# A change to a kernel

A Trainium2 kernel in raw Bass for eight cores. Each change is traced through the code before it is run; then its result is given, and at the end why.

## The inputs

From the reference program:

~~~python
kernel_name = 'mk_recurrent_d1_jaxref_1024_19e06c'
def setup_inputs(seed: int = 0):
    np.random.seed(seed)
    _w = jnp.asarray
    def _L0_attn_setup():
        import jax, jax.numpy as jnp
        import numpy as np
        EMBED_DIM = 1024
        NUM_HEADS = 16
        CONTEXT = 250
        MAX_PERIOD = 10000.0
        HEAD_DIM = EMBED_DIM // NUM_HEADS
        def _apply_rope(q, k):
            B, H, T, D = q.shape
            ds = jnp.arange(D // 2, dtype=jnp.float32)
            freqs = jnp.exp(ds * (-np.log(MAX_PERIOD) * 2.0 / D))
            ts = jnp.arange(T, dtype=jnp.float32)
            ang = ts[:, None] * freqs[None, :]
            cos = jnp.cos(ang)
            sin = jnp.sin(ang)
            def rot(x):
                xr = x.reshape(B, H, T, D // 2, 2)
                xa, xb = (xr[..., 0], xr[..., 1])
                ya = xa * cos - xb * sin
                yb = xa * sin + xb * cos
                return jnp.stack([ya, yb], axis=-1).reshape(B, H, T, D)
            return (rot(q), rot(k))
        key = jax.random.key(seed)
        k1, k2, k3 = jax.random.split(key, 3)
        B, T = (2, 2048)
        query = jax.random.normal(k1, (B, T, EMBED_DIM), jnp.float32)
        in_proj_w = jax.random.normal(k2, (3 * EMBED_DIM, EMBED_DIM), jnp.float32) * EMBED_DIM ** (-0.5)
        out_proj_w = jax.random.normal(k3, (EMBED_DIM, EMBED_DIM), jnp.float32) * EMBED_DIM ** (-0.5)
        return {'query': query, 'in_proj_w': in_proj_w, 'out_proj_w': out_proj_w}
    _L0_attn_in = _L0_attn_setup()
    def _L0_ffn_setup():
        import jax, jax.numpy as jnp
        import numpy as np
        import math
        D_IN = 1024
        FEATURES = (4096, 4096, 1024)
        BATCH, SEQ = (8, 2048)
        def _conn_dense(kernel_bool, x):
            w = jnp.where(kernel_bool, jnp.float32(1.0), jnp.float32(-1.0))
            return x @ w
        key = jax.random.key(seed)
        kx, kk0, kk1, kk2 = jax.random.split(key, 4)
        x = jax.random.normal(kx, (BATCH, SEQ, D_IN), dtype=jnp.float32)
        k0 = jax.random.randint(kk0, (2 * D_IN, FEATURES[0]), 0, 2).astype(jnp.bool_)
        k1 = jax.random.randint(kk1, (FEATURES[0], FEATURES[1]), 0, 2).astype(jnp.bool_)
        k2 = jax.random.randint(kk2, (FEATURES[1], FEATURES[2]), 0, 2).astype(jnp.bool_)
        s0 = jnp.asarray(1.0 / math.sqrt(2 * D_IN), dtype=jnp.float32)
        s1 = jnp.asarray(1.0 / math.sqrt(FEATURES[0]), dtype=jnp.float32)
        s2 = jnp.asarray(1.0 / math.sqrt(FEATURES[1]), dtype=jnp.float32)
        return {'x': x, 'k0': k0, 'k1': k1, 'k2': k2, 's0': s0, 's1': s1, 's2': s2}
    _L0_ffn_in = _L0_ffn_setup()
    _d = {
        "L0_attn_query": _L0_attn_in["query"],
        "L0_attn_in_proj_w": _L0_attn_in["in_proj_w"],
        "L0_attn_out_proj_w": _L0_attn_in["out_proj_w"],
        "L0_ffn_k0": _L0_ffn_in["k0"],
        "L0_ffn_k1": _L0_ffn_in["k1"],
        "L0_ffn_k2": _L0_ffn_in["k2"],
        "L0_ffn_s0": _L0_ffn_in["s0"],
        "L0_ffn_s1": _L0_ffn_in["s1"],
        "L0_ffn_s2": _L0_ffn_in["s2"],
    }
    _x0 = _d["L0_attn_query"]
    _d["L0_attn_query"] = jax.random.normal(jax.random.fold_in(jax.random.key(seed), 1), (8, 2048, 1024), dtype=_x0.dtype)
    del _x0
    return _d
~~~

## The kernel

This version passes the check below. Parts that the changes do not touch are left out, as marked.

~~~python
import numpy as np
import ml_dtypes
import concourse.bass as bass
import concourse.mybir as mybir
from concourse.bass_utils import run_bass_kernel_spmd
F32 = mybir.dt.float32
F16 = mybir.dt.float16
BF16 = mybir.dt.bfloat16
F8 = mybir.dt.float8e4
U8 = mybir.dt.uint8
U16 = mybir.dt.uint16
U32 = mybir.dt.uint32
# ... lines 13 to 16 left out
NB = 4
# ... lines 18 to 31 left out
F0_FROM = 2
F0_ROUNDS = ["q k 1 6 7 2 5 v 4 3".split()] + ["1 6 q 7 2 5 k 4 v 3".split()] * 7
# ... lines 34 to 40 stand in the diff
LN_SLOT = [4, 17, 30, 43]
WP_ORDER = [("qk", 0), ("qk", 1), ("qk", 2), ("qk", 3), ("v", 0), ("v", 1), ("qk", 4), ("qk", 5), ("qk", 6),
            ("v", 2), ("v", 3), ("qk", 7)]
# ... lines 44 to 51 left out
def build_nc():
# ... lines 53 to 58 left out
    dk2 = nc.dram_tensor("k2", [4, 2, 128, 4096], U8, kind="ExternalInput")
# ... lines 60 to 65 left out
    dw0 = nc.dram_tensor("w0s", [8, 128, 4096], U8, kind="Internal")
    dw0t = nc.dram_tensor("w0t", [8, 128, 4096], U8, kind="Internal")
# ... lines 68 to 77 left out
    ringA = sbuf("ringA", [128, 8 * 4096], U8)
    ringF = [ringA[:, i * 4096:(i + 1) * 4096] for i in range(8)]
    ringP = [sbuf(f"ringP{i}", [128, 4096], U8) for i in range(4)]
# ... lines 81 to 104 left out
    first = [at(f"first{i}", [128, 4096], U8, h2, i * 8192 + 4096) for i in range(4)]
# ... lines 106 to 117 left out
    ps = [nc.alloc_psum_tensor(f"ps{i}", [128, 512], F32) for i in range(8)]
    def sem(name):
        return nc.alloc_semaphore(name)
# ... lines 121 to 129 left out
    s_pst = [sem(f"dma_P_store{i}") for i in range(4)]
    s_dst = [sem(f"dma_D_store{i}") for i in range(4)]
# ... lines 132 to 135 left out
    s_w2 = sem("dma_w2_store")
# ... lines 137 to 139 left out
    s_ob = [sem(f"dma_ob{i}") for i in range(4)]
    s_out = [sem(f"dma_out{i}") for i in range(4)]
# ... lines 142 to 149 stand in the diff
    d_s20 = sem("dve_f0_s2")
    d_s30 = sem("dve_f0_s3")
    d_c220 = sem("dve_f0_c22")
# ... lines 153 to 159 stand in the diff
    p_f0 = sem("pe_f0")
    p_w = sem("pe_product")
    p_qk = sem("pe_qk")
    p_v = sem("pe_v")
# ... lines 164 to 229 left out
    def ft_unit(t):
        G, u = divmod(t, 14)
# ... lines 232 to 234 left out
    def av_bank(b, c):
        if b == 0:
            return 7
        G, u = divmod(6 * c + 9, 14)
        return ft_bank(G, 1 if 4 <= u < 10 else 6, 1)
    def m0_no(b, g):
# ... lines 241 to 248 stand in the diff
        return (4 if b else 3) + 2 * j + hh
# ... lines 250 to 263 left out
    for (qi, i), slot in K2_SLOT.items():
        ring_add(("k2", qi, i), slot)
# ... lines 266 to 280 left out
    for n, key in enumerate(ring_seq):
# ... lines 282 to 285 left out
    def ring_tile(key):
        return ringF[ring[key][0]]
# ... lines 288 to 302 left out
    q_count, p_stores, p_seen = {}, [0] * 4, {}
# ... lines 304 to 346 left out
    def ring_key_free(key):
        kind = key[0]
        if kind == "a":
            g = key[1]
            return [(p_f0, 4 * g + 4), (s_dst[g % 4], 16 * (g // 4 + 1))]
# ... lines 352 to 362 left out
        if kind == "k2":
# ... lines 364 to 370 left out
            return [(p_w, f2_done(0, 1, 3))]
# ... lines 372 to 378 stand in the diff
        return [(p_w, f2_done(key[1], 1, key[2]))]
    with nc.Block() as block:
        @block.sync
        def _(e):
# ... lines 383 to 389 left out
            def load_seq(n):
                key = ring_seq[n]
                if key[0] == "d":
                    if key[1] == 1:
                        e.wait_ge(s_dst[key[2] % 4], 16 * 2)
# ... lines 395 to 401 stand in the diff
                    if m in RAW:
                        load(key, dk1.ap()[g, RAW[m]])
                    else:
                        load(key, dw1.ap()[g, TSUM[m]])
                else:
                    _k, b, m, i = key
                    if m in RAW:
                        load(key, dk2.ap()[RAW[m], i])
                    else:
                        load(key, dw2.ap()[TSUM[m], i])
            def load_r(g, qi):
                load(("r", g, qi), dk1.ap()[g, qi])
            def prob_transpose(b, s):
                c, h = divmod(s, 2)
# ... lines 416 to 420 left out
            def h2_transpose(b, t):
                G, m, c = ft_unit(t)
                if b >= F0_FROM and G == 0:
# ... lines 424 to 437 left out
            def load_q(b, kind, j):
                t = WO_TILE[j] if kind == "wo" else wp_tile(kind, j)
                if kind == "qk":
                    if j >= 2:
                        e.wait_ge(p_qk, 16 * b + 2 * (j - 2) + 2)
                    else:
                        e.wait_ge(p_op, 8 * b - (0 if j else 2))
                elif kind == "v":
                    if j >= 2:
# ... lines 447 to 454 stand in the diff
                    e.wait_ge(p_qk, 16 * b + 16)
                else:
                    e.wait_ge(p_v, 8 * b + 8)
                if b == 1 or b == 2 and kind != "wo":
                    e.wait_ge(s_pst[t], 16 * p_seen[(b, kind, j)])
# ... lines 460 to 478 stand in the diff
                cols = slice(b * 512, (b + 1) * 512)
# ... lines 480 to 485 left out
            for g in range(8):
                if g >= 5:
                    e.wait_ge(p_f0, [12, 15, 19][g - 5])
# ... lines 489 to 499 left out
            for b in range(NB):
                base = base_of.get(b, 0)
                fbase = base + (16 if b >= F0_FROM else 8)
                if b >= F0_FROM:
                    for r in range(8):
                        if r < 6:
                            load_q(b, "qk", r + 2)
                        load_seq(base + 8 + 2 * r)
                        load_seq(base + 9 + 2 * r)
                        if r == 3:
                            load_q(b, "v", 2)
                            load_q(b, "v", 3)
                    for j in range(4):
                        load_q(b, "wo", j)
# ... lines 514 to 529 stand in the diff
                        if t >= 2:
                            h2_transpose(b, t - 2)
# ... lines 532 to 542 stand in the diff
                        elif pos == 5 and g + 2 < 8:
                            load_r(g + 2, 1)
# ... lines 545 to 553 left out
                    if b == 0:
                        for i in k2_at.get(t, []):
                            load(("k2",) + k2_seq[i], dk2.ap()[k2_seq[i][0], k2_seq[i][1]])
                if b + 1 < NB:
                    load_tables(b + 1)
                if b == 0:
                    for n in range(8):
                        load_seq(n)
# ... lines 562 to 566 left out
                    e.wait_ge(s_w2, 16 * 4)
# ... lines 568 to 578 left out
            for n in range(8):
                tt, fh = out_tile(NB - 1, n)
# ... lines 581 to 587 left out
        def _(e):
# ... lines 589 to 600 left out
            def store_p(b, n):
# ... lines 602 to 604 left out
                e.dma_start(dwb.ap()[wp_row(kind, j)], ringP[t][:].bitcast(BF16)).then_inc(s_pst[t], 16)
            def store_t(g, which):
                if which == 0:
                    e.wait_ge(v_t1, g + 1)
                    e.dma_start(dw1.ap()[g, 0], ring_tile(("r", g, 1))[:]).then_inc(s_t1[g % 2], 16)
# ... lines 610 to 613 left out
                    e.wait_ge(v_t3, g + 1)
                    e.dma_start(dw1.ap()[g, 2], x3_tile(g)[:]).then_inc(s_t3[g % 2], 16)
# ... lines 616 to 621 stand in the diff
                e.dma_start(xb[:], dx.ap()[t * 128:(t + 1) * 128, :]).then_inc(s_x, 16)
            def load_wo(j):
# ... lines 624 to 635 left out
                e.dma_start(ringP[t][:].bitcast(BF16), dwp.ap()[wp_row("wo", j)]).then_inc(s_P[t], 16)
            def store_w2(w, i):
                if w == 0:
                    e.wait_ge(v_t1w, i + 1)
                    src, s = quad(h1, "s3"), s_w2
                elif w == 1:
                    e.wait_ge(a_t2w, i + 1)
                    src, s = quad(h1, "s4"), s_w2
                elif w == 2:
                    e.wait_ge(v_t3w, i + 1)
                    e.dma_start(dw2.ap()[2, i], ring_tile(("k2", 1, i))[:]).then_inc(s_w2a, 16)
                    return
                else:
                    e.wait_ge(a_t4w, i + 1)
                    e.dma_start(dw2.ap()[3, i], ring_tile(("k2", 2, i))[:]).then_inc(s_w2b, 16)
                    return
                e.dma_start(dw2.ap()[w, i], src[:, i * 2048:(i + 1) * 2048].bitcast(U8)).then_inc(s, 16)
            def load_ob(b, n):
                tt, fh = out_tile(b, n)
# ... lines 655 to 665 left out
            def store_out(b, n):
                tt, fh = out_tile(b, n)
# ... lines 668 to 672 left out
            def keep(g):
                e.wait_ge(v_d0, g + 1)
                e.dma_start(dw0.ap()[g], ring_tile(("a", g))[:]).then_inc(s_dst[g % 4], 16)
# ... lines 676 to 712 left out
            for j in range(4):
                t = WO_TILE[j]
                e.wait_ge(s_P[t], 16)
                e.dma_start(dwb.ap()[wp_row("wo", j)], ringP[t][:].bitcast(BF16)).then_inc(s_pst[t], 16)
# ... lines 717 to 729 left out
            for b in range(1, NB):
                if b == 1:
                    load_stage(1, 2)
                    load_stage(1, 3)
                    for n in range(KEPT0):
# ... lines 735 to 747 stand in the diff
                    if b + 1 < NB:
# ... lines 749 to 752 left out
        def _(e):
# ... lines 754 to 768 left out
            def f0_unit(b, g, u):
# ... lines 770 to 782 left out
                for kc in range(8):
                    col = (u * 8 + kc) * 128
                    ins = e.matmul(ps[bk][:], w[:, col:col + 128], xn[:, kc * 512:kc * 512 + 512],
                                   start=kc == 0, stop=kc == 7)
                ins.then_inc(p_f0, 1)
                bank_free[bk] = (a_f0, 32 * b + k + 1)
            def f0_product(b, g, m):
# ... lines 790 to 796 left out
                if g == 0 and m == 6:
                    e.wait_ge(v_xs, 4 * (b - F0_FROM) + 4)
# ... lines 799 to 802 left out
                dt, tt = [ring_tile((k, b, g))[:].bitcast(F8) for k in "dt"]
                for fc in range(2):
                    for kc in range(4):
                        if m in F0_RAW:
                            kh, k2 = F0_RAW[m]
# ... lines 808 to 814 stand in the diff
                            o = (k2 * 4 + kc) * 512 + th * 256
                            a = xn[:, o:o + 256]
                        else:
                            a = xs[m][:, kc * 256:kc * 256 + 256]
                        ins = e.matmul(ps[bk][:, fc * 256:fc * 256 + 256], w, a,
                                       start=fresh and fc == 0 and kc == 0, stop=fc == 1 and kc == 3,
# ... lines 821 to 824 left out
            def wait_p(b, kind, j):
                n = WP_ORDER.index((kind, j)) if kind != "wo" else 0
                if kind == "wo" and b == 0:
                    e.wait_ge(s_P[WO_TILE[j]], 16)
                elif kind != "wo" and (b == 0 or b == 1 and n < KEPT0):
                    e.wait_ge(a_cast, cast_no(b, n))
                else:
                    t = WO_TILE[j] if kind == "wo" else wp_tile(kind, j)
                    e.wait_ge(s_Q[t], 16 * q_count[(b, kind, j)])
            def qk_unit(b, g, isk):
                bk = 3 + isk
                wait_bank(bk)
                wait_p(b, "qk", g)
                w = ringP[wp_tile("qk", g)][:].bitcast(BF16)
                for kc in range(8):
                    col = (isk * 8 + kc) * 128
                    ins = e.matmul(ps[bk][:], w[:, col:col + 128], xn[:, kc * 512:kc * 512 + 512],
                                   start=kc == 0, stop=kc == 7)
                ins.then_inc(p_qk, 1)
                bank_free[bk] = (v_rope, 16 * b + 2 * g + isk + 1)
            def v_unit(b, g):
                half, tt = divmod(g, 4)
# ... lines 847 to 854 left out
                ins.then_inc(p_v, 1)
# ... lines 856 to 892 left out
            def unit(b, t):
# ... lines 894 to 906 left out
                if G == 0 and c == 0:
                    if m == 1:
                        e.wait_ge(a_f0, 32 * b + (29 if b >= F0_FROM else 30))
                    elif m == 2:
# ... lines 911 to 918 stand in the diff
                    e.wait_ge(d_s2, w_no + 1)
# ... lines 920 to 926 left out
                for kc in range(16):
                    ins = e.matmul(ps[bk][:], a[:, kc * 256 + c * 128:kc * 256 + c * 128 + 128], w[:, :, kc, :],
                                   start=fresh and kc == 0, stop=kc == 15, skip_group_check=True)
# ... lines 930 to 936 left out
            def product(g, m):
# ... lines 938 to 964 left out
                for fc in range(2):
                    for kc in range(16):
                        col = (fc * 16 + kc) * 128
# ... lines 968 to 1014 left out
                            w = ring_tile(("k2", {7: 1, 4: 2, 3: 3}[m], i))[:].bitcast(F8)
# ... lines 1016 to 1035 left out
            def outproj(b, n):
                tt, fh = out_tile(b, n)
# ... lines 1038 to 1040 left out
                for j in (2 * fh, 2 * fh + 1):
                    wait_p(b, "wo", j)
# ... lines 1043 to 1090 left out
        def _(e):
            def ln_inv(t):
                o = 16 * (t % 2)
                e.wait_ge(v_stat, t + 1)
                e.activation(lnst[:, o + 14:o + 15], lnst[:, o + 13:o + 14], AF.Ln, bias=eps[:]).then_inc(a_ln, 1)
                e.wait_ge(a_ln, t + 1)
                e.activation(lnst[:, o + 15:o + 16], lnst[:, o + 14:o + 15], AF.Exp, scale=-0.5).then_inc(a_inv, 1)
# ... lines 1098 to 1102 left out
            def cast(b, n):
# ... lines 1104 to 1106 left out
                if j >= 2:
                    if kind == "qk":
                        e.wait_ge(p_qk, 16 * b + 2 * (j - 2) + 2)
                    else:
                        e.wait_ge(p_v, 8 * b + 4)
                elif b:
                    e.wait_ge(p_op, 8 if j else 4)
                if p_seen[(b, kind, j)]:
                    e.wait_ge(s_pst[t], 16 * p_seen[(b, kind, j)])
                e.copy(ringP[t][:].bitcast(BF16), stage[n % 4][:]).then_inc(a_cast, 1)
            def f0_evict(b, g, u):
                k = 4 * g + u
                kh, fc = divmod(u, 2)
                e.wait_ge(p_f0, 32 * b + k + 1)
                dst = h1[:, 0:16384].rearrange("p (kh th kc n) -> p kh th kc n", kh=2, th=2, kc=16)[:, kh, :, 2 * g + fc]
                e.activation(dst, ps[k % 3][:].rearrange("p (th n) -> p th n", th=2), AF.Relu,
                             scale=sg[:, 0:1]).then_inc(a_f0, 1)
            def v_evict(b, j):
                e.wait_ge(p_v, 8 * b + j + 1)
                half, tt = divmod(j, 4)
                e.copy(vv[(4 * b + tt) % 6][:, half * 512:half * 512 + 512],
                       ps[7 if b >= F0_FROM else 5 + j % 2][:]).then_inc(a_v, 1)
            def f0m_evict(b, g, m):
# ... lines 1130 to 1135 left out
                if m == 2:
                    e.wait_ge(p_m0, m0_done(b, g, 2))
                    name, part = "a11", ps[0]
                elif m == 5:
                    e.wait_ge(d_c220, n + 1)
                    name, part = "a22", s1[par]
                elif m == 4:
                    e.wait_ge(d_c210, n + 1)
                    name, part = "a21", s3[par]
                elif m == 3:
                    e.wait_ge(d_c120, n + 1)
                    name, part = "a12", s2[par]
                else:
                    return
# ... lines 1150 to 1158 stand in the diff
                n = 32 * b + 2 * s + j
                f = first_col(b, i)
                if j == 0 and 16 * b + s >= 2:
                    e.wait_ge(*(pt_done(b, s - 2) if s >= 2 else pt_done(b - 1, s + 14)))
                for hh in range(2):
# ... lines 1164 to 1166 left out
                    col = 2 * (n % 4) + hh
                    e.activation(dst, src, AF.Exp, bias=mng[:, col:col + 1], scale=-1.0,
                                 accum_out=sums[:, col:col + 1]).then_inc(a_exp, 1)
# ... lines 1170 to 1174 left out
            def ft_evict(b, t):
# ... lines 1176 to 1183 left out
                elif m == 2:
# ... lines 1185 to 1187 left out
                    e.activation(s3h[c][:], ps[ft_bank(G, 2, c)][:], AF.Relu, scale=sg[:, 1:2]).then_inc(a_c11, 1)
                elif m == 4:
                    e.wait_ge(d_c21, w_no + 1)
                    e.activation(s1h[c][:], s1[c][:], AF.Relu, scale=sg[:, 1:2]).then_inc(a_r21, 1)
                elif m == 5:
                    e.wait_ge(d_c22, w_no + 1)
                    e.activation(s3h[c][:], s3[c][:], AF.Relu, scale=sg[:, 1:2]).then_inc(a_r22, 1)
                elif m == 3:
                    e.wait_ge(d_c12, w_no + 1)
                    e.activation(s2h[c][:], s2[c][:], AF.Relu, scale=sg[:, 1:2]).then_inc(a_r12, 1)
            def f1_evict(b, g, m):
# ... lines 1199 to 1205 left out
                elif m == 2:
                    e.wait_ge(p_w, f1_done(b, g, 2))
                    e.activation(h2_part("a11", g), ps[0][:], AF.Relu, scale=sg[:, 1:2]).then_inc(a_c11, 1)
                elif m == 5:
                    e.wait_ge(d_c22, w_no + 1)
                    e.activation(h2_part("a22", g), s3[par][:], AF.Relu, scale=sg[:, 1:2]).then_inc(a_r22, 1)
                elif m == 4:
                    e.wait_ge(d_c21, w_no + 1)
                    e.activation(h2_part("a21", g), s1[par][:], AF.Relu, scale=sg[:, 1:2]).then_inc(a_r21, 1)
                elif m == 3:
                    e.wait_ge(d_c12, w_no + 1)
                    e.activation(h2_part("a12", g), s2[par][:], AF.Relu, scale=sg[:, 1:2]).then_inc(a_r12, 1)
            def t_cast(g, which, half):
                cols = slice(half * 2048, half * 2048 + 2048)
                if which == 2:
                    t, s, bias, scale = x2_tile(g), a_t2, 3.0, -2.0
                else:
                    t, s, bias, scale = ring_tile(("r", g, 2)), a_t4, -4.0, 2.0
# ... lines 1224 to 1226 left out
            def silu(b, m, c, src):
# ... lines 1228 to 1232 left out
                e.activation(gb[n % 2][:], src, AF.Silu, scale=fin[:]).then_inc(s, 1)
            def w2_cast(which, i):
                if which == 2:
                    w, s, bias, scale = quad(h1, "s4")[:, i * 2048:(i + 1) * 2048].bitcast(U8), a_t2w, 3.0, -2.0
                else:
                    w, s, bias, scale = ring_tile(("k2", 2, i))[:], a_t4w, -4.0, 2.0
                e.wait_ge(v_x4w, i + 1)
                e.activation(w.bitcast(F8), w, AF.Copy, bias=bias, scale=scale, saturate=False).then_inc(s, 1)
            e.wait_ge(g_set, 3)
            e.activation(lnst[:, 30:31], eps[:], AF.Ln, bias=eps[:])
# ... lines 1243 to 1246 left out
            ln_evict(3)
# ... lines 1248 to 1253 stand in the diff
                            if kind == "v":
                                v_evict(b, r)
                            elif kind.isdigit():
                                f0m_evict(b, r, int(kind))
# ... lines 1258 to 1263 stand in the diff
                        cast(b, done)
                        done += 1
# ... lines 1266 to 1268 left out
                for t in range(57):
# ... lines 1270 to 1273 left out
                    g, pos = divmod(t, 7)
                    s, r = divmod(t, 3)
# ... lines 1276 to 1278 left out
                        av_evict(b, (t - 9) // 6)
# ... lines 1280 to 1289 stand in the diff
                        elif g + 1 < 8:
# ... lines 1291 to 1316 left out
        def _(e):
            own = 0
            def mark(ins):
                nonlocal own
                ins.then_inc(v_own, 1)
                own += 1
            def settle():
                e.wait_ge(v_own, own)
# ... lines 1325 to 1333 left out
            def ln_norm(t, buf):
# ... lines 1335 to 1346 left out
                e.tensor_scalar(dst[:], buf[:], lnst[:, o + 12:o + 13], lnst[:, o + 15:o + 16],
                                op0=ALU.subtract, op1=ALU.mult).then_inc(v_xn, 1)
# ... lines 1349 to 1372 left out
            def wsum(g, q):
                r = [ring_tile(("r", g, qi))[:] for qi in range(4)]
                x3, x2, y = x3_tile(g)[:], x2_tile(g)[:], y_tile(g)[:]
                if q == 1:
# ... lines 1377 to 1380 left out
                    elif g <= 2:
                        e.wait_ge(p_qk, 16)
                        e.wait_ge(s_pst[g % 2], 16 * seen0[g % 2])
# ... lines 1384 to 1387 left out
                    e.tensor_tensor(x3.bitcast(U16), r[1].bitcast(U16), r[3].bitcast(U16),
                                    op=ALU.subtract).then_inc(v_x3, 1)
                elif q == 2:
# ... lines 1391 to 1393 left out
                    if g == 1:
                        e.wait_ge(p_v, 8)
                        e.wait_ge(s_pst[2], 16 * seen0[2])
# ... lines 1397 to 1400 left out
                    e.tensor_tensor(x2.bitcast(U16), x3.bitcast(U16), r[0].bitcast(U16),
                                    op=ALU.subtract).then_inc(v_x2, 1)
# ... lines 1403 to 1405 left out
                elif q == 3:
# ... lines 1407 to 1409 left out
                    if g == 1:
                        e.wait_ge(s_pst[3], 16 * seen0[3])
# ... lines 1412 to 1415 left out
                    e.tensor_tensor(r[2].bitcast(U16), r[2].bitcast(U16), x2.bitcast(U16),
                                    op=ALU.add).then_inc(v_x4, 1)
# ... lines 1418 to 1428 left out
            def rope(b, g, isk):
# ... lines 1430 to 1433 left out
                e.wait_ge(p_qk, n + 1)
                if n >= 2:
                    e.wait_ge(v_rope, n - 1)
                mark(e.stream_shuffle(sw[:], bank[:], swmask))
                mark(e.tensor_mul(tr[:], bank[:], cosb[:]))
                e.wait_ge(v_own, own - 1)
                mark(e.tensor_mul(sw[:], sw[:], sinb[:]))
                settle()
                e.tensor_add(dst, tr[:], sw[:]).then_inc(v_rope, 1)
            def h1_sums(b, g):
                cols = slice(g * 512, (g + 1) * 512)
                a11, a21, a12, a22, t2, t3, t4 = [quad(h1, n)[:, cols]
                                                  for n in ("a11", "a21", "a12", "a22", "s2", "s3", "s4")]
                e.wait_ge(a_f0, 32 * b + 4 * g + 4)
                if b == 1 and g == 0:
                    e.wait_ge(s_w2, 16 * 4)
                mark(e.tensor_sub(t3, a11, a21))
                settle()
                mark(e.tensor_add(a21, a21, a22))
                settle()
                mark(e.tensor_sub(t2, a21, a11))
                settle()
                e.tensor_sub(t4, t2, a12).then_inc(v_h1, 1)
            def h1_bulk(b, first, last):
# ... lines 1458 to 1463 stand in the diff
                settle()
                e.tensor_sub(t2, a21, a11).then_inc(v_h1, last - first + 1)
            def h1_s4(b):
                e.wait_ge(v_h1, 8 * b + 8)
                e.tensor_sub(quad(h1, "s4"), quad(h1, "s2"), quad(h1, "a12")).then_inc(v_s4, 1)
            def token_sums(b):
# ... lines 1470 to 1472 left out
                n = 4 * (b - F0_FROM)
# ... lines 1474 to 1481 left out
            def f0m_combine(b, g, m):
# ... lines 1483 to 1500 left out
                elif m == 4:
                    e.wait_ge(d_c220, n + 1)
# ... lines 1503 to 1531 stand in the diff
                a11, a21, a12, a22 = [quad(h2, n) for n in ("a11", "a21", "a12", "a22")]
# ... lines 1533 to 1535 left out
                if b == 0:
                    for s in (a_c11, a_r21, a_r22):
                        e.wait_ge(s, wg(b, 6 + part // 3) + 1)
                else:
                    for q in ("c11", "c21", "c22"):
                        for c in range(2):
                            e.wait_ge(*hT_done(b, 2 + part // 3, q, c))
                if part == 0:
                    e.wait_ge(p_w, done(1))
                    mark(e.tensor_sub(t3[:, cols], a11[:, cols], a21[:, cols]))
                elif part == 1:
                    settle()
                    mark(e.tensor_add(a21[:, cols], a21[:, cols], a22[:, cols]))
                elif part == 2:
                    settle()
                    e.wait_ge(p_w, done(2))
                    mark(e.tensor_sub(t2[:, cols], a21[:, cols], a11[:, cols]))
# ... lines 1553 to 1596 left out
            def rowmax(b, s, j):
# ... lines 1598 to 1602 left out
                for hh in range(2):
                    e.wait_ge(p_sc, 2 * n + hh + 1)
                    col = 2 * (n % 4) + hh
                    e.tensor_tensor_reduce(Tb[n % 2][:, hh * 384 + f:hh * 384 + 384],
                                           ps[score_bank(b, j, hh)][:, f:384],
                                           mask[:, f:384], scale=-0.125, scalar=3.0e38, op0=ALU.add,
                                           op1=ALU.min, accum_out=mng[:, col:col + 1]).then_inc(v_ttr, 1)
            def scale_p(b, s, j):
# ... lines 1611 to 1617 left out
                for hh in range(2):
                    pr = Pb[s % 2][:, (2 * j + hh) * 384 + f:(2 * j + hh) * 384 + 384]
                    col = 2 * (n % 4) + hh
# ... lines 1621 to 1631 left out
            def w2_raw(qi, i, area, m):
                e.wait_ge(p_w, f1_done(0, 7, m))
                ring_wait(e, ("k2", qi, i))
                return e.tensor_scalar(quad(h1, area)[:, i * 2048:(i + 1) * 2048].bitcast(U32),
                                       ring_tile(("k2", qi, i))[:].bitcast(U32), 7, 0xB8B8B8B8,
                                       op0=ALU.logical_shift_left, op1=ALU.bitwise_xor)
            def w2_t1(i):
                r11, r12 = ring_tile(("k2", 0, i))[:], ring_tile(("k2", 1, i))[:]
                ring_wait(e, ("k2", 1, i))
# ... lines 1641 to 1647 left out
            def w2_x(i):
                r11, r12, r21, r22 = [ring_tile(("k2", qi, i))[:] for qi in range(4)]
                x2 = quad(h1, "s4")[:, i * 2048:(i + 1) * 2048]
                ring_wait(e, ("k2", 3, i))
# ... lines 1652 to 1655 left out
                e.tensor_tensor(r21.bitcast(U16), r21.bitcast(U16), x2.bitcast(U16), op=ALU.add).then_inc(v_x4w, 1)
            def w2_t3(i):
                r12, r22 = ring_tile(("k2", 1, i))[:], ring_tile(("k2", 3, i))[:]
# ... lines 1659 to 1681 left out
            settle()
            mark(e.tensor_scalar(fin[:], sc[:, 2:3], sab[:, 1:2], sab[:, 0:1], op0=ALU.mult, op1=ALU.mult))
            settle()
            mark(e.tensor_scalar_mul(fin[:], fin[:], 4.0 / H2_SCALE))
            settle()
            e.tensor_scalar_mul(sg[:, 1:2], sg[:, 1:2], H2_SCALE).then_inc(v_scal, 1)
            for b in range(NB):
# ... lines 1689 to 1692 left out
                if b >= F0_FROM:
                    for r in range(8):
                        for kind in F0_ROUNDS[r]:
                            if kind in "qk":
# ... lines 1697 to 1700 left out
                            elif kind in "67543":
                                f0m_combine(b, r, int(kind))
# ... lines 1703 to 1710 stand in the diff
                    if b == 0 and r == 7:
                        wsum(0, 3)
# ... lines 1713 to 1718 stand in the diff
                        for g in {3: (0, 1), 4: (2,), 5: (3,), 6: (4, 5), 7: (6,)}.get(r, ()):
                            h1_sums(b, g)
                    if b == 0 and r >= 5:
                        for q in {5: (1,), 6: (2,), 7: ()}[r]:
                            wsum(0, q)
# ... lines 1724 to 1731 stand in the diff
                    for i in range(4):
                        e.wait_ge(s_out[i], 16 * 2 * b)
                for t in range(56):
                    g, pos = divmod(t, 7)
# ... lines 1736 to 1741 left out
                    s, r = divmod(t, 3)
# ... lines 1743 to 1752 left out
                    elif t < 54:
                        G, m, _c = ft_unit(t + 2 - t % 2)
# ... lines 1755 to 1766 stand in the diff
                    for j in range(4):
                        n = 4 * (b + 1) + j
# ... lines 1769 to 1825 left out
def _prep(L0_attn_query, L0_attn_in_proj_w, L0_attn_out_proj_w,
# ... lines 1827 to 1832 left out
    wo = wout.reshape(2, 512, 2, 4, 128).transpose(0, 2, 4, 3, 1).reshape(4, 128, 2048)
# ... lines 1834 to 1841 left out
    k2 = np.ascontiguousarray(np.asarray(L0_ffn_k2)).view(np.uint8)
    k2 = np.ascontiguousarray(
# ... lines 1844 to 1869 left out
~~~

## The check

Each version is built for the chip and then run in the instruction-level simulator with its race detector on. The run must end, and the outputs must be finite and agree with the reference within bounds. A version can fail by a data race, a semaphore race, a deadlock, NaN or inf, wrong values, a read of memory that it has not written, or a refusal by the build. The simulator fills memory that was never written with NaN and refuses most reads of bytes that still belong to an earlier tile. The race detector takes semaphore waits and drains, with what follows from them, as order. Queue order serves between TensorE's matmuls and transposes, except in the row-tile case below; on another engine it does not order a compute instruction's write after an earlier compute instruction's read, whatever the distance. It also counts as data races, when nothing orders them, two engines on one PSUM bank and 32-partition quadrant, reads included; two matmuls from different row tiles of one tiling mode into one bank and quadrant; and two Pool instructions in which different Q7 cores both read or both write the same 16 partitions, the cores being counted from each operand's start partition. A wait on an engine's compute instruction covers its earlier compute instructions. Most reads of SBUF or PSUM bytes last written under another tensor's name are refused, padding included.

## Change 1, to the kernel above

~~~diff
--- before.py
+++ after.py
@@ -34,7 +34,7 @@
 F0_ORDERS = [[int(i) for i in r if i.isdigit()] for r in F0_ROUNDS]
 F0_BANK = {1: 0, 2: 0, 6: 1, 5: 2, 3: 2, 7: 5, 4: 6}
 F0_RAW = {1: (0, 0), 2: (0, 1), 3: (1, 1)}
-F0_T = {5: 0, 7: 1, 6: 2, 4: 3}
+F0_T = {5: (1, 0), 6: (0, 0), 7: (1, 1), 4: (0, 1)}
 FIRST_F = 8
 ROUNDS = [["f q f k f".split()] * 4 + ["f q f v k f v".split()] * 3 + ["f q v f k v f".split()]]
 ROUNDS += [["f q f k f".split()] * 4 + ["f q f v k f v".split()] * 4] * (NB - 1)
@@ -142,8 +142,7 @@
     s_fin = [sem(f"dma_last_out{i}") for i in range(4)]
     s_pt = [[sem(f"dma_probT{i}_{h}") for h in range(2)] for i in range(2)]
     s_xT = sem("dma_xT")
-    s_dl = [sem(f"dma_D_again{i}") for i in range(2)]
-    s_t0 = [sem(f"dma_D_sums_store{i}") for i in range(2)]
+    s_t0 = [sem(f"dma_D_sums_store{i}") for i in range(8)]
     p_m0 = sem("pe_f0_product")
     a_s10 = sem("act_f0_s1")
     a_t0 = sem("act_D_sums")
@@ -153,7 +152,6 @@
     d_c210 = sem("dve_f0_c21")
     d_c120 = sem("dve_f0_c12")
     v_xs = sem("dve_token_sums")
-    v_dy = sem("dve_D_bytes")
     v_dx = sem("dve_D_sums")
     v_s4 = sem("dve_h1_S4")
     s_hT = {q: [sem(f"dma_h2T_{q}_{c}") for c in range(2)] for q in ("c11", "c21", "c22", "c12")}
@@ -241,8 +239,6 @@
         return 8 * (b - F0_FROM) + g
     def m0_done(b, g, m):
         return 7 * m0_no(b, g) + F0_ORDERS[g].index(m) + 1
-    def d_tiles(g):
-        return ringP[2 * (g % 2)], ringP[2 * (g % 2) + 1]
     def hT_done(b, G, q, c):
         return s_hT[q][c], 16 * (4 * (b - 1) + G + 1)
     def score_bank(b, j, hh):
@@ -372,7 +368,7 @@
         if kind in "dt" and key[1] >= F0_FROM:
             return [(p_m0, m0_done(key[1], key[2], 3))]
         if kind == "d":
-            return [(p_f0, 32 * key[1] + 4 * key[2] + 4)]
+            return [(s_t0[key[2]], 16)]
         if kind == "f1":
             _k, b, g, m = key
             return [(p_w, ft_done(b, g // 2, m, 1))]
@@ -395,7 +391,7 @@
                     load(key, dw0.ap()[key[2]])
                 elif key[0] == "t":
                     if key[1] == F0_FROM:
-                        e.wait_ge(s_t0[key[2] % 2], 16 * 4)
+                        e.wait_ge(s_t0[key[2]], 16)
                     load(key, dw0t.ap()[key[2]])
                 elif key[0] == "f1":
                     _k, b, g, m = key
@@ -447,8 +443,6 @@
                         e.wait_ge(p_v, 8 * b + 4)
                     else:
                         e.wait_ge(p_op, 8 * b - (0 if j else 2))
-                elif b == 1:
-                    e.wait_ge(s_t0[t // 2], 16 * 4)
                 elif t == 0:
                     e.wait_ge(p_qk, 16 * b + 14)
                 elif t == 1:
@@ -460,19 +454,6 @@
                 if b == 2:
                     e.wait_ge(s_pst[t], 16 * p_stores[t])
                 e.dma_start(ringP[t][:].bitcast(BF16), dwb.ap()[wp_row(kind, j)]).then_inc(s_Q[t], 16)
-            def load_d(g):
-                if g < 2:
-                    e.wait_ge(p_qk, 32)
-                    e.wait_ge(p_v, 16)
-                    if g == 0:
-                        for i in range(4):
-                            e.wait_ge(s_dst[i], 16 * 2)
-                else:
-                    e.wait_ge(v_dx, 2 * (g - 1))
-                if g < 2:
-                    for i in (2 * g, 2 * g + 1):
-                        e.wait_ge(s_pst[i], 16 * p_seen[(2, "qk" if i < 2 else "v", i % 2)])
-                e.dma_start(d_tiles(g)[0][:], dw0.ap()[g]).then_inc(s_dl[g % 2], 16)
             def load_tables(b):
                 if b:
                     e.wait_ge(a_av, 8 * b)
@@ -514,16 +495,17 @@
                 elif b:
                     load_seq(base + 8)
                     load_seq(base + 9)
-                    for r in range(8):
-                        if r in (1, 2, 3, 5, 6, 7):
-                            load_seq(base + 8 + [0, 2, 3, 4, 0, 5, 6, 7][r])
-                        if 4 <= r < 6:
-                            load_q(b, "qk", r + 2)
-                        if r == 5:
-                            load_q(b, "v", 2)
-                            load_q(b, "v", 3)
-                    load_d(0)
-                    load_d(1)
+                    load_q(b, "qk", 6)
+                    load_seq(base + 10)
+                    load_seq(base + 11)
+                    load_q(b, "qk", 7)
+                    load_q(b, "v", 2)
+                    load_q(b, "v", 3)
+                    load_seq(base + 12)
+                    for j in range(4):
+                        load_q(b, "wo", j)
+                    for n in range(13, 16):
+                        load_seq(base + n)
                 for t in range(58 if b else 57):
                     g, pos = divmod(t, 7)
                     if b:
@@ -532,11 +514,6 @@
                             if t % 2 == 0:
                                 load_seq(fbase + 6 + t)
                                 load_seq(fbase + 7 + t)
-                        if b == 1 and t % 5 == 2 and 12 <= t < 42:
-                            load_d((t - 2) // 5)
-                        if b == 1 and t == 46:
-                            for j in range(4):
-                                load_q(b, "wo", j)
                     elif g < 8:
                         if pos == 1 and g + 2 < 8:
                             load_r(g + 2, 0)
@@ -616,6 +593,9 @@
                 else:
                     e.wait_ge(a_t4, 2 * g + 2)
                     e.dma_start(dw1.ap()[g, 3], ring_tile(("r", g, 2))[:]).then_inc(s_t4[g % 2], 16)
+            def store_d(g):
+                e.wait_ge(a_t0, 3 * g + 3)
+                e.dma_start(dw0t.ap()[g], ring_tile(("d", 1, g))[:]).then_inc(s_t0[g], 16)
             def load_x(t):
                 if t > 4:
                     e.wait_ge(v_xn, t)
@@ -735,13 +715,17 @@
                         store_p(1, n)
                         if n + 4 < KEPT0:
                             load_stage(1, n + 4)
+                        if n == 1:
+                            store_d(0)
+                            store_d(1)
+                    for g in range(2, 6):
+                        store_d(g)
                 if b + 1 < NB:
                     for j in range(4):
                         load_x(4 * (b + 1) + j)
-                        if b == 1:
-                            for g in (2 * j, 2 * j + 1):
-                                e.wait_ge(a_t0, 3 * g + 3)
-                                e.dma_start(dw0t.ap()[g], d_tiles(g)[1][:]).then_inc(s_t0[g % 2], 16)
+                        if b == 1 and j == 0:
+                            for g in (6, 7):
+                                store_d(g)
                 for n in range(4):
                     load_ob(b, n)
                 for n in range(8):
@@ -808,7 +792,8 @@
                             col = ((kh * 2 + fc) * 8 + k2 * 4 + kc) * 128
                             w = dt[:, col:col + 128]
                         else:
-                            col = F0_T[m] * 1024 + (fc * 4 + kc) * 128
+                            kh, k2 = F0_T[m]
+                            col = ((kh * 2 + fc) * 8 + k2 * 4 + kc) * 128
                             w = tt[:, col:col + 128]
                         if m in (1, 2, 4):
                             th, k2 = {1: (0, 0), 2: (0, 1), 4: (1, 1)}[m]
@@ -911,8 +896,8 @@
                         e.wait_ge(a_f0, 32 * b + 32)
                     elif m == 6:
                         e.wait_ge(v_h1, 8 * b + 8)
-                    elif m == 3 and b >= F0_FROM:
-                        e.wait_ge(v_s4, b - F0_FROM + 1)
+                    elif m == 3:
+                        e.wait_ge(v_s4, b)
                 if m == 2:
                     e.wait_ge(a_s1, w_no + 1)
                 elif m == 7:
@@ -1150,9 +1135,13 @@
                 e.activation(quad(h1, name)[:, g * 512:(g + 1) * 512], part[:], AF.Relu,
                              scale=sg[:, 0:1]).then_inc(a_f0, 1)
             def d_cast(g, part):
-                a, z, scale, bias = [(0, 2048, 2.0, -16.0), (2048, 3072, 2.0, -12.0), (3072, 4096, -2.0, 16.0)][part]
-                t = d_tiles(g)[1][:, a:z]
-                e.wait_ge(v_dx, 2 * g + (1 if part == 0 else 2))
+                t = ring_tile(("d", 1, g))[:]
+                scale, bias = [(2.0, -16.0), (2.0, -12.0), (-2.0, 16.0)][part]
+                if part == 0:
+                    t = t[:, 2048:4096]
+                else:
+                    t = t[:, 0:2048].rearrange("p (f z n) -> p f z n", f=2, z=2)[:, :, part - 1]
+                e.wait_ge(v_dx, g + 1)
                 e.activation(t.bitcast(F8), t, AF.Copy, bias=bias, scale=scale, saturate=False).then_inc(a_t0, 1)
             def exps(b, s, j):
                 i = 2 * (s % 2) + j
@@ -1248,6 +1237,11 @@
             e.wait_ge(v_scal, 1)
             for b in range(NB):
                 done = 0
+                sums_due = {(0, i): [(0, i)] for i in range(3)}
+                sums_due.update({(1, i): [(1, i)] for i in range(3)})
+                sums_due[(4, 0)], sums_due[(4, 1)], sums_due[(4, 2)] = [(2, 0), (2, 1)], [(2, 2), (3, 0)], [(3, 1), (3, 2)]
+                sums_due.update({(5, i): [(4, i)] for i in range(3)})
+                sums_due.update({(7, i): [(5, i)] for i in range(3)})
                 if b >= F0_FROM:
                     for r in range(8):
                         for kind in F0_ROUNDS[r]:
@@ -1258,6 +1252,10 @@
                 for kind, r, j in phase_a(b) if b < F0_FROM else ():
                     if kind == "f":
                         f0_evict(b, j // 4, j % 4)
+                        if b == 1 and r >= 0:
+                            if (r, j % 3) in sums_due:
+                                for dg, part in sums_due[(r, j % 3)]:
+                                    d_cast(dg, part)
                     if kind == "v":
                         v_evict(b, j)
                     if b < 2 and done < WP_CASTS[b][r] and (r >= 0 or j >= 4):
@@ -1280,10 +1278,9 @@
                     for j in range(4):
                         if b + 1 < NB and t == LN_SLOT[j] + 1:
                             ln_inv(4 * (b + 1) + j)
-                    if b == 1 and 7 <= t < 47:
-                        dg, part = divmod(t - 7, 5)
-                        if part < 3:
-                            d_cast(dg, part)
+                    if b == 1 and t in (1, 2):
+                        for part in range(3):
+                            d_cast(5 + t, part)
                     if b == 0 and g < 8:
                         if pos < 2:
                             t_cast(g, 4, pos)
@@ -1458,6 +1455,8 @@
                 cols = slice(first * 512, last * 512 + 512)
                 a11, a21, a22, t2, t3 = [quad(h1, n)[:, cols] for n in ("a11", "a21", "a22", "s2", "s3")]
                 e.wait_ge(a_f0, 32 * b + 4 * last + 4)
+                if b == 1 and first == 0:
+                    e.wait_ge(s_w2, 16 * 4)
                 mark(e.tensor_sub(t3, a11, a21))
                 settle()
                 mark(e.tensor_add(a21, a21, a22))
@@ -1503,29 +1502,22 @@
                     e.tensor_add(s3[par][:], s3[par][:], bank[:]).then_inc(d_c210, 1)
                 elif m == 3:
                     e.tensor_sub(s2[par][:], s2[par][:], bank[:]).then_inc(d_c120, 1)
-            def d_sums(g, part):
-                dt, tt = d_tiles(g)
-                y = dt[:].bitcast(U16).rearrange("p (c f z n) -> p c f z n", c=2, f=2, z=2)
+            def d_sums(g):
+                d = ring_tile(("d", 1, g))[:]
+                y = d.bitcast(U16).rearrange("p (c f z n) -> p c f z n", c=2, f=2, z=2)
                 y11, y12, y21, y22 = y[:, 0, :, 0], y[:, 1, :, 0], y[:, 0, :, 1], y[:, 1, :, 1]
-                x1, x3, x2, x4 = [tt[:, i * 1024:(i + 1) * 1024].bitcast(U16).rearrange("p (f n) -> p f n", f=2)
-                                  for i in range(4)]
-                if part == 0:
-                    e.wait_ge(s_dl[g % 2], 16 * (g // 2 + 1))
-                    e.tensor_scalar(dt[:].bitcast(U32), dt[:].bitcast(U32), 6, 0x03030303,
-                                    op0=ALU.logical_shift_right, op1=ALU.bitwise_and).then_inc(v_dy, 1)
-                    e.wait_ge(v_dy, 2 * g + 1)
-                    e.tensor_scalar(y12, y12, 0x0808, None, op0=ALU.bitwise_or).then_inc(v_dy, 1)
-                elif part == 1:
-                    e.wait_ge(v_dy, 2 * g + 2)
-                    if g >= 2:
-                        e.wait_ge(s_t0[g % 2], 16 * (g // 2))
-                    mark(e.tensor_tensor(x1, y12, y11, op=ALU.subtract))
-                    mark(e.tensor_tensor(x3, y12, y22, op=ALU.subtract))
-                    settle()
-                    mark(e.tensor_tensor(x2, x3, y11, op=ALU.subtract))
-                else:
-                    settle()
-                    e.tensor_tensor(x4, x2, y21, op=ALU.add).then_inc(v_dx, 2)
+                e.wait_ge(p_f0, 32 + 4 * g + 4)
+                mark(e.tensor_scalar(d.bitcast(U32), d.bitcast(U32), 6, 0x03030303,
+                                     op0=ALU.logical_shift_right, op1=ALU.bitwise_and))
+                settle()
+                mark(e.tensor_scalar(y12, y12, 0x0808, None, op0=ALU.bitwise_or))
+                settle()
+                mark(e.tensor_tensor(y22, y12, y22, op=ALU.subtract))
+                mark(e.tensor_tensor(y12, y12, y11, op=ALU.subtract))
+                settle()
+                mark(e.tensor_tensor(y11, y22, y11, op=ALU.subtract))
+                settle()
+                e.tensor_tensor(y21, y11, y21, op=ALU.add).then_inc(v_dx, 1)
             def h2_sums(part, b):
                 n = 6 if b else 7
                 cols = slice(0, n * 512) if part < 3 else slice(n * 512, 4096)
@@ -1703,8 +1695,9 @@
                         if r == 5:
                             h1_bulk(b, 0, 3)
                 for r in range(8) if b < F0_FROM else ():
-                    if b and r != 5:
-                        h1_sums(b, [0, 1, 2, 3, 4, 0, 5, 6][r])
+                    if b and r == 0:
+                        d_sums(0)
+                        d_sums(1)
                     rope(b, r, 0)
                     if b == 0 and r in (0, 4, 5):
                         conv0({0: 3, 4: 6, 5: 7}[r])
@@ -1713,6 +1706,10 @@
                     rope(b, r, 1)
                     if b == 0 and r == 7:
                         wsum(0, 5)
+                    if b and r in (2, 3, 4, 6, 7):
+                        d_sums({2: 2, 3: 3, 4: 4, 6: 5, 7: 6}[r])
+                    if b and r == 5:
+                        h1_bulk(b, 0, 3)
                     if b == 0 and r in (1, 2):
                         conv0({1: 4, 2: 5}[r])
                     if b == 0:
@@ -1724,8 +1721,11 @@
                 if b and b < F0_FROM:
                     conv(("f1", b, 0, 1))
                     conv(("f1", b, 1, 1))
-                if b < F0_FROM:
+                if b == 0:
                     h1_sums(b, 7)
+                elif b == 1:
+                    h1_bulk(b, 4, 7)
+                    d_sums(7)
                 if b == 0:
                     e.wait_ge(s_mask, 16)
                 else:
@@ -1755,12 +1755,8 @@
                         conv(("f1", b, 2 * G + t % 2, m))
                     if b >= F0_FROM and t == 1:
                         h1_bulk(b, 4, 7)
-                    if b >= F0_FROM and t == 6:
+                    if b and t == 6:
                         h1_s4(b)
-                    if b == 1 and 4 <= t < 44:
-                        dg, part = divmod(t - 4, 5)
-                        if part < 3:
-                            d_sums(dg, part)
                     if b and t == 54:
                         for i in range(2):
                             conv(("f2", b, 1, i))
~~~

### Trace

1. Hunks in order.
- `F0_T` maps each summed product to a (kh, k2) pair.
- `s_t0` grows from 2 to 8 semaphores; `s_dl` and `v_dy` go; `d_tiles` (pairs of `ringP`) goes.
- `ring_key_free` for "d" of this batch waits `(s_t0[key[2]], 16)`; loads of "t" wait `s_t0[g]` at 16.
- `load_q` loses its `b == 1` wait on `s_t0`; `load_d` goes.
- The sync queue's batch 1 order of `load_seq` and `load_q` changes.
- `store_d(g)` writes `dw0t[g]` from ring tile `("d", 1, g)`; the calls move.
- `f0_product` indexes the t tile with the new pairs; `unit` waits `v_s4` at `b` for m == 3.
- `d_cast` works in place on the ring tile, driven by `sums_due` and by t in (1, 2).
- `h1_bulk` gains the `s_w2` wait and serves batch 1; `h1_s4` runs for b >= 1.
- `d_sums(g)` becomes one in-place routine on the ring tile.

2. Layout of the sums. A tile is 4096 bytes, 2048 U16, viewed as `(c f z n)` with 2, 2, 2, 256. In bytes that is c*2048 + f*1024 + z*512. The PE column is `((kh * 2 + fc) * 8 + k2 * 4 + kc) * 128` = kh*2048 + fc*1024 + k2*512 + kc*128. So c = kh, f = fc, z = k2. The old x1 = y12 - y11 served m 5, x3 = y12 - y22 served 7, x2 = x3 - y11 served 6, and x4 = x2 + y21 served 4. Now x3 lands in y22 = (1,1), x1 in y12 = (1,0), x2 in y11 = (0,0) and x4 in y21 = (0,1). `F0_T = {5: (1, 0), 6: (0, 0), 7: (1, 1), 4: (0, 1)}` agrees. Values are right if the instructions execute one after another.

3. Casts. Part 0 takes bytes 2048:4096 (x1 and x3) with 2, -16. Part 1 takes z = 0 of the first half (x2) with 2, -12. Part 2 takes z = 1 (x4) with -2, 16. Those are the old constants for the same sums. The views of two 512-byte runs are ordinary SBUF patterns for ScalarE. Nothing wrong in the mapping.

4. Order inside `d_sums`, on VectorE. The first two writes are each followed by `settle()`, which waits `v_own` for everything marked. Then come
`mark(e.tensor_tensor(y22, y12, y22, op=ALU.subtract))`
`mark(e.tensor_tensor(y12, y12, y11, op=ALU.subtract))`
with no `settle()` between them. The first reads y12: for g = 0, bytes 2048..2559 and 3072..3583 of ring tile `("d", 1, 0)` on every partition. The second writes exactly those bytes. Does anything order this write after that read? `mark` only increments `v_own`; it waits for nothing. The next `settle()` stands after the second instruction. The check says that, outside TensorE, queue order does not order a write after an earlier read, whatever the distance. The Trainium skill, on VectorE, calls the DRAIN between operations a start-to-start gap and not a data-visibility fence, so it gives no order to rely on either. The same file's `h1_sums` has precisely this shape, `mark(e.tensor_sub(t3, a11, a21))` then `settle()` then `mark(e.tensor_add(a21, a21, a22))`, with the wait in place. In the old `d_sums` no such pair existed, since x1 and x3 were written to a second tile and the subtractions only read y12. This is an unordered write after a read, for all eight g, on every schedule.

5. The rest of `d_sums`. `y11` written after the `settle()` follows both readers of y11 and the writer of y22: ordered. `y21` follows another `settle()`. The last one increments `v_dx`, and a wait on it covers the earlier ones. The tile is read by f0 matmuls before; `e.wait_ge(p_f0, 32 + 4 * g + 4)` covers all four units of g. The load's own completion is implied through those matmuls. Closed apart from step 4.

6. Does `a_t0` count what `store_d` thinks? `store_d(g)` waits `3 * g + 3`. Batch 1's f units are numbered j, with `FIRST_F = 8` and three f per round, so if the first eight go before round 0 (`phase_a` is left out), round r holds j = 8+3r to 10+3r and j % 3 runs 2, 0, 1. Rounds 0 and 1 do part 2, 0, 1 of g 0 and then g 1: six in all, and stores 0 and 1 are sound. In round 4 the key (4, 2) comes first: casts (3,1), (3,2), counts 7 and 8. Then (4, 0): (2,0), (2,1), counts 9 and 10. Then (4, 1): (2,2), (3,0). `store_d(2)` waits for 9, which is met at (2,0), before (2,1) and (2,2) have written.

7. That leads to a second possible race: the DMA reads all 4096 bytes of tile `("d", 1, 2)` while ScalarE still casts bytes 0..2047 of it. It rests on the unit numbering in unseen `phase_a`, so it is weaker than step 4, yet of the same kind. `store_d(3)` waits 12, the total after both, so it is sound.

8. Deadlock. VectorE `d_sums(2)` after `rope(b, 2, 1)` needs `p_f0` 44, that is j = 11, round 1. `d_sums(3)` in round 3 needs j = 15, round 2. Casts in round 4 need `v_dx` 4, made in round 3. Round 5 needs 5, made at r == 4 and needing j = 19, round 3. Round 7 needs 6, made at r == 6. ScalarE at t 1 and 2 needs 7 and 8; `d_sums(7)` follows `h1_bulk(b, 4, 7)`, needing `p_f0` 64, the last unit. No cycle shows. The gating of `store_d` by `store_p` and `KEPT0` has left-out lines.

9. `v_s4`. `h1_s4(b)` at t == 6 increments once for b = 1, 2, 3, so the waits at 1, 2 and 3 agree. It waits `v_h1` at `8 * b + 8`; batch 1's two bulks add 4 and 4. Consistent. Whether the s4 area's earlier stores are all covered by `16 * 4` on `s_w2` rests on left-out lines; the same value stood in `h1_sums`.

10. Reuse of the ring tile. Its next load waits `s_t0[g]` at 16, after the store, hence after the counted casts. The "t" loads wait the same per-g semaphore, each incremented once by 16. No semaphore confusion.

11. Weighing. The write of y12 behind an unwaited read of y12 is certain on every schedule and first occurs at g = 0 in batch 1, before the doubtful store of g = 2. No earlier build refusal, hang or bad value was found. The forecast is that the race detector reports a data race on the ring tile in `d_sums`.

Verdict before the run: it fails with a data race (chance of passing: 4 in 100).

### Result

The version failed with a data race.

~~~text
RaceCondition: Single-core race (core 0)
READ(ringA) without proper synchronization with prior op WRITE(ringA) which is Activation instruction #271, but this READ is only synchronized with Activation instructions through #270. The current op is SDMA packets on SWDGE queue 0 (qPoolDynamic) engines 0,1,2,3,4,5,6,7,8,9,10,11,12,13,14,15 (#111 on engine 0).
Prior Instruction I-12946 : ACT Activation out=[dt.float8e4@ringA_set+8192:[[32768, 128], [1024, 2], [1, 512]]] in=[dt.uint8@ringA_set+8192:[[32768, 128], [1024, 2], [1, 512]], -12, 2, 0] func=ActivationFunctionType.Copy  update:S[act_D_sums]++1
Current Instruction I-1574 :  PL DMACopy out=[dt.uint8@w0t_set+1048576:[[4096, 128], [1, 4096]]] in=[dt.uint8@ringA_set+8192:[[32768, 128], [1, 4096]]] queue=qPoolDynamic mode=Copy oob_is_err=True cce_op=AluOpType.bypass single_packet=False ant_dge_precooked=False  update:S[dma_D_sums_store2]+=16
~~~

## Trying a fix

Step 6 found it: `w0t_set+1048576` is `dw0t[2]`, `I-1574` is `store_d(2)`. `I-12946`, Activation #271 with bias -12, is cast (2,1), one past the ninth count. The casts need g order. Step 4's unwaited overwrite of y12 also gets a `settle()`.

~~~diff
--- before.py
+++ after.py
@@ -1240,5 +1240,5 @@
                 sums_due = {(0, i): [(0, i)] for i in range(3)}
                 sums_due.update({(1, i): [(1, i)] for i in range(3)})
-                sums_due[(4, 0)], sums_due[(4, 1)], sums_due[(4, 2)] = [(2, 0), (2, 1)], [(2, 2), (3, 0)], [(3, 1), (3, 2)]
+                sums_due[(4, 2)], sums_due[(4, 0)], sums_due[(4, 1)] = [(2, 0), (2, 1)], [(2, 2), (3, 0)], [(3, 1), (3, 2)]
                 sums_due.update({(5, i): [(4, i)] for i in range(3)})
                 sums_due.update({(7, i): [(5, i)] for i in range(3)})
@@ -1514,4 +1514,5 @@
                 settle()
                 mark(e.tensor_tensor(y22, y12, y22, op=ALU.subtract))
+                settle()
                 mark(e.tensor_tensor(y12, y12, y11, op=ALU.subtract))
                 settle()
~~~

Round 4 now casts g 2 as counts 7, 8 and 9 and g 3 as 10 to 12, so both stores wait for their whole tile. The first casts need `v_dx` at 3 instead of 4, so no cycle is added. The extra `settle()` waits only for VectorE's own earlier work. A fault in the new load order or in the reuse of the h1 areas may still be hidden, since part of that code is left out. Chance of passing: 71 in 100.

The patched version passed the check.

The pass confirms that `store_d(2)` now waits for all three casts of its tile, by a cure: apart from the added `settle()`, only the order of the casts changed, and no wait was loosened. Their old order rests on the left-out `phase_a`, which the message bears out. The extra `settle()` was not tested alone, so its need is unproven. The patched version was not run on a chip.

## Why change 1 failed

A wait on a running count covers the engine's instructions only up to the one that brings the count to the awaited value, so the wait for `3 * g + 3` stands for tile g only while all three casts of that tile are among the first `3 * g + 3`, as they are for every tile when the casts come in g order; this follows from `d_cast` and `store_d`. Before the change `divmod(t - 7, 5)` gave that order. A chip is exposed too: the Trainium skill's overview says that engines run in parallel and synchronize only through semaphores, so the DMA could store uncast bytes into `dw0t`.

The trace in hindsight. The forecast of a data race was right, but its leading cause was not the one reported; step 7, from step 6's counts, held the real pair.

Step 11's "the race detector reports a data race on the ring tile in `d_sums`" is false: no instruction of `d_sums` is in the reported pair. The message names the later `store_d(2)`, although `d_sums(0)` comes ahead of it.

Step 7's "weaker than step 4" is therefore false as a ranking. Step 4 is right that the printed code has no wait between its two instructions, but the runs do not bear out the fault it makes certain "on every schedule": the first did not report it, and the patched version has a `settle()` there. It remains open for a chip.

Step 6 guessed the eight units before round 0, `phase_a` being left out; the message bears the guess out.

To carry over. When a store waits on a running count over per-tile steps that a table schedules, list the steps in the order the loop really reaches the keys, since a remainder such as `j % 3` need not start at 0, and check which steps the count covers.
